# A change to a kernel

A Trainium2 kernel in raw Bass. Each change is traced through the code before it is run; then its result is given, and at the end why.

## The inputs

From the reference program:

~~~python
kernel_name = 'mk_prb_d1_jaxref_r4_a31bfd'
_drawn_inputs = setup_inputs
def setup_inputs(seed: int=0):
    np.random.seed(seed)
    _w = jnp.asarray
    def _L0_attn_setup():
        import jax, jax.numpy as jnp
        import numpy as np
        import math
        B, L, D_MODEL = (2, 512, 256)
        NUM_HEADS = 16
        FEATURE_DIM = 16
        HEAD_DIM = D_MODEL // NUM_HEADS
        EPS = 1e-12
        def taylor_exp(x):
            d = x.shape[-1]
            r2 = math.sqrt(2.0)
            rd = math.sqrt(d)
            rrd = math.sqrt(rd)
            x2 = (x[..., :, None] * x[..., None, :]).reshape(*x.shape[:-1], d * d) / r2
            ones = jnp.ones_like(x[..., :1])
            return jnp.concatenate([ones, x / rrd, x2 / rd], axis=-1)
        key = jax.random.key(seed)
        k0, k1, k2, k3, k4 = jax.random.split(key, 5)
        hidden_states = jax.random.normal(k0, (B, L, D_MODEL), dtype=jnp.float32)
        s = 1.0 / math.sqrt(D_MODEL)
        Wq = jax.random.normal(k1, (FEATURE_DIM * NUM_HEADS, D_MODEL), dtype=jnp.float32) * s
        Wk = jax.random.normal(k2, (FEATURE_DIM * NUM_HEADS, D_MODEL), dtype=jnp.float32) * s
        Wv = jax.random.normal(k3, (NUM_HEADS * HEAD_DIM, D_MODEL), dtype=jnp.float32) * s
        Wo = jax.random.normal(k4, (D_MODEL, NUM_HEADS * HEAD_DIM), dtype=jnp.float32) * s
        return {'hidden_states': hidden_states, 'Wq': Wq, 'Wk': Wk, 'Wv': Wv, 'Wo': Wo}
    _L0_attn_in = _L0_attn_setup()
    def _L0_ffn_setup():
        import jax, jax.numpy as jnp
        import numpy as np
        E = 8
        TOP_K = 2
        DIM = 256
        HID = 512
        key = jax.random.key(seed)
        k1, k2, k3, k4, k5 = jax.random.split(key, 5)
        s = 0.02
        x = jax.random.normal(k1, (2, 512, DIM), dtype=jnp.float32)
        Wg = jax.random.normal(k2, (DIM, E), dtype=jnp.float32) * s
        W1 = jax.random.normal(k3, (E, DIM, HID), dtype=jnp.float32) * s
        W2 = jax.random.normal(k4, (E, DIM, HID), dtype=jnp.float32) * s
        W3 = jax.random.normal(k5, (E, HID, DIM), dtype=jnp.float32) * s
        return {'x': x, 'Wg': Wg, 'W1': W1, 'W2': W2, 'W3': W3}
    _L0_ffn_in = _L0_ffn_setup()
    _d = {'L0_attn_hidden_states': _L0_attn_in['hidden_states'], 'L0_attn_Wq': _L0_attn_in['Wq'], 'L0_attn_Wk': _L0_attn_in['Wk'], 'L0_attn_Wv': _L0_attn_in['Wv'], 'L0_attn_Wo': _L0_attn_in['Wo'], 'L0_ffn_Wg': _L0_ffn_in['Wg'], 'L0_ffn_W1': _L0_ffn_in['W1'], 'L0_ffn_W2': _L0_ffn_in['W2'], 'L0_ffn_W3': _L0_ffn_in['W3']}
    _x0 = _d['L0_attn_hidden_states']
    _d['L0_attn_hidden_states'] = jax.random.normal(jax.random.fold_in(jax.random.key(seed), 1), (8, 512, 256), dtype=_x0.dtype)
    del _x0
    return _d
def setup_inputs(seed=0):
    import zlib
    import numpy as np
    out = dict(_drawn_inputs(seed))
    spreads = {}
    factors = {'L0_ffn_Wg': 3.884, 'L0_ffn_W1': 3.387, 'L0_ffn_W2': 3.356, 'L0_ffn_W3': 3.354}
    for name, (base, spread) in spreads.items():
        noise = np.random.default_rng([zlib.crc32(name.encode()), seed]).standard_normal(out[name].shape)
        drawn = base * np.exp(spread * noise) if base else spread * noise
        out[name] = jnp.asarray(drawn.astype(out[name].dtype))
    for name, factor in factors.items():
        out[name] = (out[name] * factor).astype(out[name].dtype)
    return out
~~~

## The kernel

This version passes the check below. Parts that the changes do not touch are left out, as marked.

~~~python
from contextlib import ExitStack
import concourse.bass as bass
from concourse import mybir
P = 128
NTOK = 4096
D = 256
NB = NTOK // P
NBATCH = 8
NE = 8
HID = 512
H = 16
NT = 2 * NB + NE - 1
NEG = -3.0e38
F32 = mybir.dt.float32
BF16 = mybir.dt.bfloat16
F32R = mybir.dt.float32r
I32 = mybir.dt.int32
U32 = mybir.dt.uint32
ALU = mybir.AluOpType
ACT = mybir.ActivationFunctionType
AX = mybir.AxisListType
class Program:
    def __init__(self, nc, ctx):
        self.nc, self.ctx = nc, ctx
        self.q = {e: [] for e in ("sync", "gpsimd", "scalar", "vector", "tensor")}
        self.sems, self.count, self.seen = {}, {}, {}
    def op(self, eng, fn, waits=(), inc=None, by=1):
        for w in waits:
            if w is None:
                continue
            name, value = w
            if self.seen.get((eng, name), 0) >= value:
                continue
            self.seen[(eng, name)] = value
            sem = self.sems[name]
            self.q[eng].append(lambda e, sem=sem, value=value: e.wait_ge(sem, value))
        if inc is None:
            self.q[eng].append(fn)
            return None
        if inc not in self.sems:
            self.sems[inc] = self.ctx.enter_context(self.nc.semaphore(inc))
            self.count[inc] = 0
        self.count[inc] += by
        sem = self.sems[inc]
        self.q[eng].append(lambda e, sem=sem: fn(e).then_inc(sem, by))
        return inc, self.count[inc]
    def dma(self, eng, fn, waits=(), inc=None):
        return self.op(eng, fn, waits, inc, 16)
    def run(self):
        with self.nc.Block() as block:
            for name in ("sync", "gpsimd", "scalar", "vector", "tensor"):
                def body(e, name=name):
                    for f in self.q[name]:
                        f(e)
                body.__name__ = name + "_body"
                {"sync": block.sync, "gpsimd": block.gpsimd, "scalar": block.scalar,
                 "vector": block.vector, "tensor": block.tensor}[name](body)
def build(nc, x, wqk, wv, wo, wg, w12, w3, out):
    with ExitStack() as ctx:
# ... lines 60 to 63 left out
        class Region:
            def __init__(self, lo, hi):
                self.at, self.hi = lo, hi
            def take(self, name, words, dt=F32, shape=None):
                lo, self.at = self.at, self.at + -(-words // 8) * 8
                assert self.at <= self.hi, (name, self.at, self.hi)
                n = words * 2 if dt == BF16 else words
                t = nc.alloc_sbuf_tensor_at(name, [P, n], dt, offset=org + 4 * lo)[:, :]
                if shape is None:
                    return t
                dims = "abcdef"[:len(shape)]
                return t.rearrange(f"p ({' '.join(dims)}) -> p {' '.join(dims)}", **dict(zip(dims, shape)))
# ... lines 76 to 79 left out
        trib = keep.take("trib", P // 2, BF16)
        onesb = keep.take("onesb", P // 2, BF16)
# ... lines 82 to 84 left out
        glist = keep.take("glist", 72, I32)
        Wg = keep.take("Wg", 16, F32, (2, NE))
        C0 = 1024
        A0 = room - 40960
        rw = Region(A0, room)
        W12h = rw.take("w12h", 16384, F32R, (NE * 4, HID))
        W12l = rw.take("w12l", 16384, F32R, (NE * 4, HID))
        B0 = rw.at
        W3 = rw.take("w3", 8192, F32, (NE * 4, D))
        psum = [ctx.enter_context(nc.psum_tensor(f"bank{i}", [P, 512], F32)) for i in range(8)]
        rb = Region(B0, room)
        XS = 4
        xa = rb.take("xa", XS * 1024, F32, (XS, 4, D))
        xb = rb.take("xb", XS * 1024, F32, (XS, 4, D))
        rc = Region(C0, A0)
        xTs = rc.take("xTs", 2048, F32, (2, 2, 512))
        st6 = rc.take("st6", 96, F32, (XS, 4, 6))
        mv = rc.take("mv", 32, F32, (XS, 4, 2))
        sm = rc.take("sm", 80, F32, (XS, 5, 4))
        iota_i = rc.take("iota_i", P, I32)
        iota = rc.take("iota", P)
        pid_i = rc.take("pid_i", 1, I32)
        pid = rc.take("pid", 1)
        L = rc.take("L", 256, F32, (NB, NE))
        eq = rc.take("eq", 256, F32, (NB, NE))
        oh = rc.take("oh", 512, F32, (2, NB, NE))
        m12 = rc.take("m12", 64, F32, (2, NB))
        ix = rc.take("ix", 32)
        Mb = rc.take("Mb", 128, BF16)
        rk = rc.take("rk", 33 * NE, F32, (NB + 1, NE))
        i8m = rc.take("i8m", NE)
        i128 = rc.take("i128", 32)
        cmp = rc.take("cmp", 72 * NE)
        tl = rc.take("tl", NE)
        end = rc.take("end", NE)
        base = rc.take("base", NE)
        sf = rc.take("sf", 64, F32, (2, NB))
        si = rc.take("si", 64, I32, (2, NB))
        abf = rc.take("abf", 128, F32, (2, 2, NB))
        ids = rc.take("ids", 32)
        tf = rc.take("tf", 72)
        RB = 8
        ohb = rc.take("ohb", RB * P, F32R, (RB, P))
        oha = rc.take("oha", RB * 72, F32R, (RB, 72))
        ST = 3
        stage = rc.take("stage", ST * 1024, F32, (ST, 2, HID))
        i8 = iota[:, 0:NE]
        t_ms = op("gpsimd", lambda e: e.memset(ones[:], 1.0), inc="c_ones")
        t_msb = op("gpsimd", lambda e: e.memset(onesb[:], 1.0), inc="c_onesb")
        t_id = op("gpsimd", lambda e: e.affine_select(
            out=ident[:], in_=ones[:], pattern=[[-1, P]], compare_op=ALU.is_equal, fill=0.0,
            base=0, channel_multiplier=1), [t_ms], "c_id")
        t_tri = op("gpsimd", lambda e: e.affine_select(
            out=tri[:], in_=ones[:], pattern=[[1, P]], compare_op=ALU.is_ge, fill=0.0,
            base=0, channel_multiplier=-1), [t_ms], "c_tri")
        t_trib = op("gpsimd", lambda e: e.affine_select(
            out=trib[:], in_=ones[:], pattern=[[1, P]], compare_op=ALU.is_gt, fill=0.0,
            base=0, channel_multiplier=-1), [t_ms], "c_trib")
        r_it = op("gpsimd", lambda e: e.iota(iota_i[:], pattern=[[1, P]], base=0, channel_multiplier=0), inc="c_iota")
        r_pi = op("gpsimd", lambda e: e.iota(pid_i[:, 0:1], pattern=[[0, 1]], base=0, channel_multiplier=1), inc="c_pid")
        xn_d = nc.dram_tensor("xn_scr", (NTOK, D), F32, kind="Internal").ap()
        xT_d = nc.dram_tensor("xt_scr", (P, 2, NTOK), F32, kind="Internal").ap()
        ys_d = nc.dram_tensor("ys_scr", (NT * P, D), F32, kind="Internal").ap()
        qk_d = nc.dram_tensor("qk_scr", (2, 2, 3, D, 512), BF16, kind="Internal").ap()
        xin = x.rearrange("(g t p) c -> g p t c", t=4, p=P)
        xno = xn_d.rearrange("(g t p) c -> g p t c", t=4, p=P)
        t_wg = dma("scalar", lambda e: e.dma_start(Wg[:], wg), inc="d_wg")
        t_xin, t_xno, t_st, t_mul, t_tr, t_ev, t_lg, t_xto, t_ws, t_wh, t_wl = ({} for _ in range(11))
        def load_x(g):
            t_xin[g] = dma("sync", lambda e: e.dma_start(xa[:, g % XS], xin[g]),
                           [t_mul.get(g - XS)], f"d_x{g % XS}")
        def load_w(n):
            t_ws[n] = dma("gpsimd", lambda e: e.dma_start(stage[:, n % ST], w12[:, 2 * n:2 * n + 2, :]),
                          [t_wl.get(n - ST)], f"d_ws{n % ST}")
        def split_w(n):
            t_wh[n] = op("scalar", lambda e: e.activation(W12h[:, 2 * n:2 * n + 2, :], stage[:, n % ST], ACT.Copy),
                         [t_ws[n]], "a_wh")
            t_wl[n] = op("vector", lambda e: e.tensor_tensor(
                W12l[:, 2 * n:2 * n + 2, :], stage[:, n % ST], W12h[:, 2 * n:2 * n + 2, :].bitcast(F32), ALU.subtract),
                [t_wh[n]], "v_wl")
        def stats(g):
            s = g % XS
            for t in range(4):
                t1 = op("vector", lambda e, t=t: e.bn_stats(st6[:, s, t, :], xa[:, s, t, :]), [t_xin[g]], "v_bn")
            for t in range(4):
                t1 = op("vector", lambda e, t=t: e.bn_aggr(mv[:, s, t, :], st6[:, s, t, :]), [t1], "v_ag")
            t1 = op("vector", lambda e: e.tensor_scalar(sm[:, s, 0, :], mv[:, s, :, 1], 1e-5, None, ALU.add), [t1], "v_ve")
            t_st[g] = op("scalar", lambda e: e.activation(sm[:, s, 1, :], sm[:, s, 0, :], ACT.Sqrt, scale=0.25), [t1], "a_sq")
        def norm_x(g):
            s = g % XS
            t1 = op("vector", lambda e: e.reciprocal(sm[:, s, 2, :], sm[:, s, 1, :]), [t_st[g]], "v_nt")
            t1 = op("vector", lambda e: e.scalar_tensor_tensor(
                sm[:, s, 3, :], sm[:, s, 0, :], 0.25, sm[:, s, 2, :], ALU.mult, ALU.mult), [t1], "v_nt")
            t1 = op("vector", lambda e: e.tensor_tensor(sm[:, s, 3, :], sm[:, s, 3, :], sm[:, s, 1, :], ALU.add), [t1], "v_nt")
            t1 = op("vector", lambda e: e.reciprocal(sm[:, s, 4, :], sm[:, s, 3, :]), [t1], "v_nt")
            for t in range(4):
                t_mul[g] = op("vector", lambda e, t=t: e.tensor_scalar(
                    xb[:, s, t, :], xa[:, s, t, :], mv[:, s, t, 0:1], sm[:, s, 4, t:t + 1],
                    ALU.subtract, ALU.mult), [t1, t_tr.get(g - XS), t_xno.get(g - XS)], "v_xn")
            if g + XS < 8:
                load_x(g + XS)
            t_xno[g] = dma("sync", lambda e: e.dma_start(xno[g], xb[:, g % XS]), [t_mul[g]], f"d_xn{g % XS}")
        def transpose_x(g):
            s = g % XS
            u = g % 2
            for k in range(2):
                for t in range(4):
                    t_tr[g] = op("tensor", lambda e, t=t, k=k: e.transpose(
                        psum[2 * u + k][:, t * P:(t + 1) * P], xb[:, s, t, k * P:(k + 1) * P], ident[:]),
                        [t_mul[g], t_id, t_ev.get(g - 2)], "p_xt")
                t_ev[g] = op("scalar", lambda e, k=k: e.activation(
                    xTs[:, u, k, :], psum[2 * u + k][:, :], ACT.Copy), [t_tr[g], t_xto.get(g - 2), t_lg.get(g - 2)], "a_xt")
            t_xto[g] = dma("sync", lambda e: e.dma_start(xT_d[:, :, g * 512:(g + 1) * 512], xTs[:, u]),
                           [t_ev[g]], f"d_xt{u}")
        def logits(g):
            for t in range(4):
                b = 4 * g + t
                for k in range(2):
                    t_lg[g] = op("tensor", lambda e, b=b, k=k, t=t: e.matmul(
                        psum[4][:, b * NE:(b + 1) * NE], xTs[:, g % 2, k, t * P:(t + 1) * P], Wg[:, k, :],
                        start=(k == 0), stop=(k == 1)), [t_ev[g], t_wg], "p_lg")
        for g in range(XS):
            load_x(g)
        for n in range(ST):
            load_w(n)
        stats(0)
        for g in range(8):
            if g + 1 < 8:
                if g + 1 < XS:
                    stats(g + 1)
            norm_x(g)
            if g + 1 < 8 and g + 1 >= XS:
                stats(g + 1)
            transpose_x(g)
            logits(g)
            for n in (2 * g, 2 * g + 1):
                split_w(n)
                if n + ST < 16:
                    load_w(n + ST)
        for i in range(2):
            t_w3 = dma("gpsimd", lambda e, i=i: e.dma_start(W3[:, 16 * i:16 * i + 16, :], w3[:, 16 * i:16 * i + 16, :]),
                       [t_tr[7], t_mul[7], *(t_xno[g] for g in range(4, 8))], "d_w3")
        t_w12 = [t_wh[15], t_wl[15]]
        def V(fn, waits=()):
            chain[0] = op("vector", fn, [chain[0], *waits], "v_rt")
            return chain[0]
        chain = [None]
        def bb(ap):
            return ap.unsqueeze(2).to_broadcast([P, NB, NE])
        def be(ap, n=NB):
            return ap.unsqueeze(1).to_broadcast([P, n, NE])
        V(lambda e: e.tensor_copy(iota[:], iota_i[:]), [r_it])
        V(lambda e: e.tensor_copy(pid[:, 0:1], pid_i[:, 0:1]), [r_pi])
        V(lambda e: e.tensor_scalar(i8m[:], i8, -8.0, None, ALU.add))
        V(lambda e: e.tensor_scalar(i128[:], iota[:, 0:32], 128.0, None, ALU.mult))
        V(lambda e: e.tensor_scalar(ids[:], i128[:], pid[:, 0:1], None, ALU.add))
        V(lambda e: e.tensor_copy(L[:], psum[4][:, 0:256].rearrange("p (b e) -> p b e", e=NE)), [t_lg[7]])
        for k in range(2):
            V(lambda e, k=k: e.tensor_reduce(m12[:, k, :], L[:], AX.X, ALU.max))
            V(lambda e, k=k: e.tensor_tensor(eq[:], L[:], bb(m12[:, k, :]), ALU.is_equal))
            V(lambda e: e.tensor_tensor(eq[:], eq[:], be(i8m[:]), ALU.mult))
            V(lambda e: e.tensor_reduce(ix[:], eq[:], AX.X, ALU.min))
            V(lambda e, k=k: e.tensor_tensor(oh[:, k], be(i8m[:]), bb(ix[:]), ALU.is_equal))
            if k == 0:
                V(lambda e: e.scalar_tensor_tensor(L[:], oh[:, 0], NEG, L[:], ALU.mult, ALU.add))
        t_M = V(lambda e: e.tensor_tensor(Mb[:].rearrange("p (b e) -> p b e", e=NE), oh[:, 0], oh[:, 1], ALU.add))
        t_rk = op("tensor", lambda e: e.matmul(psum[5][:, 0:256], trib[:], Mb[:], start=True, stop=False,
                                               skip_group_check=True), [t_M, t_trib, t_msb], "p_rk")
        for b in range(NB):
            n = NB - b
            t_rk = op("tensor", lambda e, b=b, n=n: e.matmul(
                psum[5][:, (b + 1) * NE:(NB + 1) * NE].rearrange("p (b e) -> p b e", e=NE), onesb[:],
                Mb[:, b * NE:(b + 1) * NE].unsqueeze(1).to_broadcast([P, n, NE]),
                start=False, stop=(b == NB - 1), skip_group_check=True), (), "p_rk")
        t_d = V(lambda e: e.tensor_tensor(wts[:, 1, :], m12[:, 1, :], m12[:, 0, :], ALU.subtract))
        t_ex = op("scalar", lambda e: e.activation(wts[:, 1, :], wts[:, 1, :], ACT.Exp), [t_d], "a_ex")
        V(lambda e: e.tensor_copy(rk[:], psum[5][:, 0:33 * NE].rearrange("p (b e) -> p b e", e=NE)), [t_rk])
        c32 = cmp[:, 0:256].rearrange("p (e i) -> p e i", e=NE)
        V(lambda e: e.tensor_tensor(c32, rk[:, NB, :].unsqueeze(2).to_broadcast([P, NE, 32]),
                                    i128[:].unsqueeze(1).to_broadcast([P, NE, 32]), ALU.is_gt))
        V(lambda e: e.tensor_reduce(tl[:], c32, AX.X, ALU.add))
        V(lambda e: e.tensor_copy(end[:, 0:1], tl[:, 0:1]))
        for i in range(1, NE):
            V(lambda e, i=i: e.tensor_tensor(end[:, i:i + 1], end[:, i - 1:i], tl[:, i:i + 1], ALU.add))
        V(lambda e: e.tensor_tensor(base[:], end[:], tl[:], ALU.subtract))
        V(lambda e: e.tensor_scalar(base[:], base[:], 128.0, None, ALU.mult))
        V(lambda e: e.tensor_tensor(rk[:, 0:NB, :], rk[:, 0:NB, :], be(base[:]), ALU.add))
        for k in range(2):
            V(lambda e, k=k: e.tensor_tensor(eq[:], oh[:, k], rk[:, 0:NB, :], ALU.mult))
            V(lambda e, k=k: e.tensor_reduce(sf[:, k, :], eq[:], AX.X, ALU.add))
        t_slots = V(lambda e: e.tensor_copy(slots[:], sf[:]))
        V(lambda e: e.tensor_scalar(si[:], slots[:], 7, None, ALU.logical_shift_right))
        V(lambda e: e.tensor_copy(abf[:, 0], si[:]))
        V(lambda e: e.tensor_scalar(si[:], slots[:], 127, None, ALU.bitwise_and))
        t_ab = V(lambda e: e.tensor_copy(abf[:, 1], si[:]))
        t_gl = {}
        for n in range(2 * NB):
            k, b = n % 2, n // 2
            op("vector", lambda e, n=n, k=k, b=b: e.tensor_scalar(
                oha[:, n % RB, :], iota[:, 0:72], abf[:, 0, k, b:b + 1], ids[:, b:b + 1], ALU.is_equal, ALU.mult),
                [t_ab, t_gl.get(n - RB)])
            t_b = op("vector", lambda e, n=n, k=k, b=b: e.tensor_scalar(
                ohb[:, n % RB, :], iota[:], abf[:, 1, k, b:b + 1], None, ALU.is_equal), (), "v_oh")
            t_gl[n] = op("tensor", lambda e, n=n: e.matmul(
                psum[6][:, 0:72], ohb[:, n % RB, :], oha[:, n % RB, :], start=(n == 0), stop=(n == 2 * NB - 1)),
                [t_b], "p_gl")
        t_list = op("vector", lambda e: e.tensor_copy(glist[:], psum[6][:, 0:72]), [t_gl[2 * NB - 1]], "v_gl")
        c72 = cmp[:].rearrange("p (t e) -> p t e", e=NE)
        V(lambda e: e.tensor_tensor(c72, iota[:, 0:72].unsqueeze(2).to_broadcast([P, 72, NE]),
                                    be(end[:], 72), ALU.is_ge))
        V(lambda e: e.tensor_reduce(tf[:], c72, AX.X, ALU.add))
        t_te = V(lambda e: e.tensor_scalar(texp[:], tf[:], 7.0, None, ALU.min))
        V(lambda e: e.tensor_scalar(wts[:, 0, :], wts[:, 1, :], 1.0, None, ALU.add), [t_ex])
        V(lambda e: e.reciprocal(wts[:, 0, :], wts[:, 0, :]))
        t_wts = V(lambda e: e.tensor_tensor(wts[:, 1, :], wts[:, 1, :], wts[:, 0, :], ALU.mult))
        rm = Region(C0, A0)
        GR = 5
        xg = rm.take("xg", GR * 256, F32, (GR, D))
# ... lines 303 to 308 left out
        t_g, t_xt, t_xh, t_xe, t_h, t_hh, t_si, t_mu, t_sp, t_se, t_y, t_ye, t_yd = ({} for _ in range(13))
        first = [t_list, t_wts, t_lg[7], t_xto[6], t_xto[7], t_w12[1], *(t_xno[g] for g in range(4, 8))]
        def gather(t):
            t_g[t] = dma("gpsimd", lambda e: e.indirect_dma_start(
                xg[:, t % GR, :], None, xn_d, bass.IndirectOffsetOnAxis(glist[:, t:t + 1].bitcast(U32), 0)),
                first + [t_xt.get(t - GR)], f"d_g{t % GR}")
        def x_transpose(t):
            for k in range(2):
                t_xt[t] = op("tensor", lambda e, k=k: e.transpose(
                    psum[4][:, k * P:(k + 1) * P], xg[:, t % GR, k * P:(k + 1) * P], ident[:]),
                    [t_g[t], t_xe.get(t - 1), t_list], "p_gt")
            src = psum[4][:, 0:256].rearrange("p (k n) -> p k n", k=2)
            t_xh[t] = op("scalar", lambda e: e.activation(xgh[:, t % 2], src, ACT.Copy),
                         [t_xt[t], t_h.get(t - 2)], "a_gt")
            t_xe[t] = op("vector", lambda e: e.tensor_tensor(xgl[:, t % 2], src, xgh[:, t % 2].bitcast(F32), ALU.subtract),
                         [t_xh[t], t_h.get(t - 2)], "v_gt")
        ev = {}
        def get_expert(t):
            def load(e):
                ev[t] = e.value_load(texp[0:1, t:t + 1], min_val=0, max_val=NE - 1)
            op("tensor", load, [t_te])
        def up(t, m):
            tok = t_hh if m == 0 else t_h
            free = t_si if m == 0 else t_mu
            for k in range(2):
                for n, (a, w) in enumerate(((xgh, W12h), (xgh, W12l), (xgl, W12h))):
                    tok[t] = op("tensor", lambda e, k=k, a=a, w=w, n=n: e.matmul(
                        psum[2 * (t % 2) + m][:, :], a[:, t % 2, k, :], w[:, bass.ds(ev[t] * 4 + (2 * k + m), 1), :],
                        start=(k == 0 and n == 0), stop=(k == 1 and n == 2)),
                        [t_xe[t], t_xh[t], *t_w12, free.get(t - 2)], "p_h" if m == 0 else "p_g")
        def glu(t):
            t_si[t] = op("scalar", lambda e: e.activation(hs[:, t % 2, :], psum[2 * (t % 2)][:, :], ACT.Silu),
                         [t_hh[t], t_mu.get(t - 2), t_list], "a_si")
            t_mu[t] = op("vector", lambda e: e.tensor_tensor(ss[:, t % 2, :], psum[2 * (t % 2) + 1][:, :],
                                                            hs[:, t % 2, :], ALU.mult),
                         [t_si[t], t_h[t], t_sp.get(t - 2)], "v_mu")
        def s_transpose(t):
            for k in range(4):
                t_sp[t] = op("tensor", lambda e, k=k: e.transpose(
                    psum[5][:, k * P:(k + 1) * P], ss[:, t % 2, k * P:(k + 1) * P], ident[:]),
                    [t_mu[t], t_se.get(t - 1)], "p_st")
            t_se[t] = op("scalar", lambda e: e.activation(sT[:, t % 2, :], psum[5][:, :], ACT.Copy),
                         [t_sp[t], t_y.get(t - 2)], "a_st")
        def down(t):
            for k in range(4):
                t_y[t] = op("tensor", lambda e, k=k: e.matmul(
                    psum[6 + t % 2][:, 0:256], sT[:, t % 2, k * P:(k + 1) * P],
                    W3[:, bass.ds(ev[t] * 4 + k, 1), :], start=(k == 0), stop=(k == 3)),
                    [t_se[t], t_ye.get(t - 2), t_w3], "p_y")
            t_ye[t] = op("vector", lambda e: e.tensor_copy(yo[:, t % 3, :], psum[6 + t % 2][:, 0:256]),
                         [t_y[t], t_yd.get(t - 3)], "v_y")
            t_yd[t] = dma("sync", lambda e: e.dma_start(ys_d[t * P:(t + 1) * P, :], yo[:, t % 3, :]),
                          [t_ye[t]], f"d_y{t % 3}")
# ... lines 362 to 382 left out
        HA = 17
        HP = 32
        ra = Region(C0, room)
        QK = ra.take("QK", 16384, BF16, (2, 2, H, 512))
        T = ra.take("T", 2 * 5120, F32, (2, 10, 512))
# ... lines 388 to 392 left out
        pre = ra.take("pre", 3 * 272, F32, (3, H, HA))
# ... lines 394 to 396 left out
        yn = ra.take("yn", 1024, F32, (4, D))
# ... lines 398 to 408 left out
        WQ, WV, WO = 0, 512, 768
        PARTS = ((0, 0), (0, 1), (1, 0))
# ... lines 411 to 420 left out
        done = {}
        def bank():
            misc[0] += 1
            return misc[0] % 2
        t_sc, t_qkr, t_qkw, t_vev, t_cs, t_av, t_sqr, t_mask = ({} for _ in range(8))
# ... lines 426 to 429 left out
        ys = (yTh, yTl)
        def get_x(b):
            t_ld[b] = dma("sync", lambda e: e.dma_start(xw[:], xT_d[:, :, b * 512:(b + 1) * 512]),
                          [t_xs.get(b - 1)] + moe_done, "d_xw")
            th = op("scalar", lambda e: e.activation(xTh[:], xw[:], ACT.Copy), [t_ld[b], t_xl.get(b - 1)], "a_xs")
            t_xs[b] = op("vector", lambda e: e.tensor_tensor(xTl[:], xw[:], xTh[:].bitcast(F32), ALU.subtract),
                         [th, t_xl.get(b - 1)], "v_xs")
# ... lines 437 to 459 left out
        QP = (0, 0, 1, 1, 0, 2)
        KP = (0, 1, 0, 1, 2, 0)
        def qk_read(b):
            n = nsp[0]
            for w, parts in ((0, QP), (1, KP)):
                for slot, a in enumerate(parts):
                    t_qkr[b] = dma("sync", lambda e, w=w, slot=slot, a=a: e.dma_start(
                        QK[16 * slot:16 * slot + 16, b % 2, w, :, :],
                        qk_d[b % 2, w, a].rearrange("(h d) n -> d h n", d=16)),
                        [t_qkw[n - 1], t_qkw[n - 2], t_sc.get((b - 2, 7))], f"d_qr{b % 2}")
        def v_chunk(b, i2):
            m = bank()
            for j in range(2):
                i = 2 * i2 + j
                for k in range(2):
                    for q, (a, w_) in enumerate(PARTS):
                        t = op("tensor", lambda e, i=i, j=j, k=k, a=a, w_=w_, q=q: e.matmul(
                            psum[6 + m][:, j * 256:(j + 1) * 256], xs[a][:, k, i * P:(i + 1) * P],
                            ws[w_][:, k, WV:WV + 256], start=(k == 0 and q == 0), stop=(k == 1 and q == 2)),
                            [mfree[m], t_wal, t_xs[b]], "p_v")
            if i2 == 1:
                t_xl[b] = t
            for j in range(2):
                i = 2 * i2 + j
                t_vev[(b, i)] = op("scalar", lambda e, i=i, j=j: e.activation(
                    vau[:, b % 2, i, :, 0:16],
                    psum[6 + m][:, j * 256:(j + 1) * 256].rearrange("p (h c) -> p h c", c=16), ACT.Copy),
                    [t, t_one, t_av.get((b - 2, 3)), t_cs.get((b - 2, 3))], "a_v")
            mfree[m] = t_vev[(b, 2 * i2 + 1)]
        def prefix(b):
            v = vau[:, b % 2]
            t = op("gpsimd", lambda e: e.tensor_copy(pre[:, 0], v[:, 0, :, 0:HA]),
                   [t_vev[(b, 3)], t_cs.get((b - 1, 3))], "g_pre")
            for i in (1, 2):
                t = op("gpsimd", lambda e, i=i: e.tensor_tensor(pre[:, i], pre[:, i - 1], v[:, i, :, 0:HA], ALU.add),
                       [t], "g_pre")
            done[("pre", b)] = t
        def cs_chunk(b, i):
            m = bank()
            o = psum[6 + m][:, 0:272].rearrange("p (h c) -> p h c", c=HA)
            t = op("tensor", lambda e: e.matmul(o, tri[:], vau[:, b % 2, i, :, 0:HA],
                                                start=True, stop=(i == 0)), [mfree[m], t_vev[(b, 3)], t_tri], "p_cs")
            if i:
                t = op("tensor", lambda e: e.matmul(o, ones[:], pre[:, i - 1],
                                                    start=False, stop=True), [done[("pre", b)]], "p_cs")
            t_cs[(b, i)] = t
            t_cse[(b, i)] = op("scalar", lambda e: e.activation(cs[:, b % 2, i, :], psum[6 + m][:, 0:272], ACT.Copy),
                               [t, done.get(("yr", b - 2))], "a_cs")
            mfree[m] = t_cse[(b, i)]
# ... lines 509 to 560 left out
        def untranspose(b, qd):
            n = 4 * b + qd
            m = bank()
            for i in range(4):
                t = op("tensor", lambda e, i=i: e.transpose(
                    psum[6 + m][:, i * P:(i + 1) * P], yw[:, n % 2, i * P:(i + 1) * P], ident[:]),
                    [mfree[m], done[("yw", n)]], "p_yw")
            done[("ywt", n)] = t
            o = yr[:, :, qd * 68:(qd + 1) * 68].rearrange("p i (h c) -> p i h c", c=HA)
            c = cs[:, b % 2, :, qd * 68:(qd + 1) * 68].rearrange("p i (h c) -> p i h c", c=HA)
            mfree[m] = op("vector", lambda e: e.tensor_tensor(
                o, psum[6 + m][:, :].rearrange("p (i h c) -> p i h c", i=4, c=HP)[:, :, :, 0:HA], c, ALU.add),
                [t, t_cse[(b, 3)], done.get(("yn", b - 1))], "v_yr")
            if qd == 3:
                done[("yr", b)] = mfree[m]
        def norm(b):
            y4 = yr.rearrange("p i (h c) -> p i h c", c=HA)
            t = op("vector", lambda e: e.tensor_scalar(rd[:], y4[:, :, :, 16], 2e-12, None, ALU.add),
                   [done[("yr", b)], done.get(("yn", b - 1))], "v_rd")
            t = op("vector", lambda e: e.reciprocal(rd[:], rd[:]), [t], "v_rd")
            done[("yn", b)] = op("gpsimd", lambda e: e.tensor_tensor(
                yn.rearrange("p i (h c) -> p i h c", c=16), y4[:, :, :, 0:16],
                rd[:].unsqueeze(3).to_broadcast([P, 4, H, 16]), ALU.mult),
                [t, done.get(("ytp", b - 1))], "g_yn")
        def yt_chunk(b, k):
            m = bank()
            for i in range(4):
                t = op("tensor", lambda e, i=i: e.transpose(
                    psum[6 + m][:, i * P:(i + 1) * P], yn[:, i, k * P:(k + 1) * P], ident[:]),
                    [mfree[m], done[("yn", b)]], "p_yt")
            done[("ytp", b)] = t
            th = op("scalar", lambda e: e.activation(yTh[:, k, :], psum[6 + m][:, :], ACT.Copy),
                    [t, done.get(("o", b - 1))], "a_yt")
            done[("yte", b, k)] = mfree[m] = op("vector", lambda e: e.tensor_tensor(
                yTl[:, k, :], psum[6 + m][:, :], yTh[:, k, :].bitcast(F32), ALU.subtract),
                [th, done.get(("o", b - 1))], "v_yt")
        xres = x.rearrange("(b i p) c -> b p i c", i=4, p=P)
        ores = out.rearrange("(b i p) c -> b p i c", i=4, p=P)
        def load_residual(b):
            done[("xr", b)] = dma("sync", lambda e: e.dma_start(xr[:], xres[b]), [done.get(("fin", b - 1))] + moe_done, "d_xr")
        t_ya = {}
        def gather_y(b, i):
            n = 4 * b + i
            for k in range(2):
                t_ya[n] = dma("gpsimd", lambda e, k=k: e.indirect_dma_start(
                    ya[:, n % 2, k, :], None, ys_d,
                    bass.IndirectOffsetOnAxis(slots[:, k, n:n + 1].bitcast(U32), 0)),
                    [*moe_done, t_slots, done.get(("ya", n - 2))], f"d_ya{n % 2}")
        def add_y(b, i):
            n = 4 * b + i
            for k in range(2):
                done[("xr", b)] = op("vector", lambda e, k=k: e.scalar_tensor_tensor(
                    xr[:, i, :], ya[:, n % 2, k, :], wts[:, k, n:n + 1], xr[:, i, :], ALU.mult, ALU.add),
                    [done[("xr", b)], t_ya[n]], "v_xr")
            done[("ya", n)] = done[("xr", b)]
        def o_chunk(b, i2):
            m = bank()
            for j in range(2):
                i = 2 * i2 + j
                for k in range(2):
                    for q, (a, w_) in enumerate(PARTS):
                        t = op("tensor", lambda e, i=i, j=j, k=k, a=a, w_=w_, q=q: e.matmul(
                            psum[6 + m][:, j * 256:(j + 1) * 256], ys[a][:, k, i * P:(i + 1) * P],
                            ws[w_][:, k, WO:WO + 256], start=(k == 0 and q == 0), stop=(k == 1 and q == 2)),
                            [mfree[m], done[("yte", b, 0)], done[("yte", b, 1)]], "p_o")
            mfree[m] = op("vector", lambda e: e.tensor_tensor(
                ob[:, 2 * i2:2 * i2 + 2, :], psum[6 + m][:, :].rearrange("p (i c) -> p i c", i=2),
                xr[:, 2 * i2:2 * i2 + 2, :], ALU.add), [t, done[("xr", b)], done.get(("out", b - 1))], "v_o")
            if i2 == 1:
                done[("o", b)] = t
                done[("fin", b)] = mfree[m]
                done[("out", b)] = dma("sync", lambda e: e.dma_start(ores[b], ob[:]), [mfree[m]], "d_out")
        def plan(b):
            front, back = [[] for _ in range(8)], [[] for _ in range(8)]
            if b:
                o = b - 1
                front[0] += [lambda: load_residual(o), lambda: gather_y(o, 0)]
                front[1] += [lambda: gather_y(o, 1)]
                back[1] += [lambda: add_y(o, 0)]
                front[2] += [lambda: gather_y(o, 2)]
                back[2] += [lambda: add_y(o, 1)]
                front[3] += [lambda: gather_y(o, 3)]
                back[3] += [lambda: add_y(o, 2), lambda: yt_chunk(o, 0)]
                front[4] += [lambda: yt_chunk(o, 1)]
                back[4] += [lambda: add_y(o, 3)]
                front[5] += [lambda: o_chunk(o, 0)]
                front[6] += [lambda: o_chunk(o, 1)]
            if b + 1 < NBATCH:
                u = b + 1
                for c in range(4):
                    (front if c < 3 else back)[c if c < 3 else 2].append(lambda c=c: qk_chunk(u, c))
                back[3] += [lambda: qk_read(u)]
                back[4] += [lambda: v_chunk(u, 0)]
                back[5] += [lambda: v_chunk(u, 1), lambda: prefix(u)]
                back[6] += [lambda: cs_chunk(u, 0), lambda: cs_chunk(u, 1)]
                back[7] += [lambda: cs_chunk(u, 2), lambda: cs_chunk(u, 3)]
                if u + 1 < NBATCH:
                    back[6] += [lambda: get_x(u + 1)]
            return front, back
        get_x(0)
        for c in range(4):
# ... lines 662 to 707 left out
def kernel(L0_attn_hidden_states, L0_attn_Wq, L0_attn_Wk, L0_attn_Wv, L0_attn_Wo,
# ... lines 709 to 712 left out
    def rows(a):
        a = np.asarray(a)
        return a.reshape(2, P, a.shape[1]).transpose(1, 0, 2)
# ... lines 716 to 728 left out
    args = [nc.dram_tensor(k, v.shape, mybir.dt.from_np(v.dtype), kind="ExternalInput").ap()
            for k, v in arrays.items()]
    args.append(nc.dram_tensor("out", (NTOK, D), F32, kind="ExternalOutput").ap())
# ... lines 732 to 735 left out
~~~

## The check

Each version is built for the chip and then run in the instruction-level simulator with its race detector on. The run must end, and the outputs must be finite and agree with the reference within bounds. A version can fail by a data race, a semaphore race, a deadlock, NaN or inf, wrong values, a read of memory that it has not written, or a refusal by the build. The simulator fills memory that was never written with NaN and refuses most reads of bytes that still belong to an earlier tile. The race detector takes semaphore waits and drains, with what follows from them, as order. Queue order serves between TensorE's matmuls and transposes, except in the row-tile case below; on another engine it does not order a compute instruction's write after an earlier compute instruction's read, whatever the distance. It also counts as data races, when nothing orders them, two engines on one PSUM bank and 32-partition quadrant, reads included; two matmuls from different row tiles of one tiling mode into one bank and quadrant; and two Pool instructions in which different Q7 cores both read or both write the same 16 partitions, the cores being counted from each operand's start partition. A wait on an engine's compute instruction covers its earlier compute instructions. Most reads of SBUF or PSUM bytes last written under another tensor's name are refused, padding included.

## Change 1, to the kernel above

~~~diff
--- before.py
+++ after.py
@@ -103,8 +103,8 @@
         sm = rc.take("sm", 80, F32, (XS, 5, 4))
         iota_i = rc.take("iota_i", P, I32)
         iota = rc.take("iota", P)
-        pid_i = rc.take("pid_i", 1, I32)
-        pid = rc.take("pid", 1)
+        ids_i = rc.take("ids_i", 32, I32)
+        ge8 = rc.take("ge8", 64, F32, (NE, NE))
         L = rc.take("L", 256, F32, (NB, NE))
         eq = rc.take("eq", 256, F32, (NB, NE))
         oh = rc.take("oh", 512, F32, (2, NB, NE))
@@ -123,11 +123,12 @@
         abf = rc.take("abf", 128, F32, (2, 2, NB))
         ids = rc.take("ids", 32)
         tf = rc.take("tf", 72)
-        RB = 8
-        ohb = rc.take("ohb", RB * P, F32R, (RB, P))
-        oha = rc.take("oha", RB * 72, F32R, (RB, 72))
         ST = 3
+        rl = Region(rc.at, A0)
         stage = rc.take("stage", ST * 1024, F32, (ST, 2, HID))
+        ohb = rl.take("ohb", 2048, F32R, (2, 2, 4, P))
+        oha = rl.take("oha", 2 * 576, F32, (2, 2, 4, 72))
+        ohi = rl.take("ohi", 2 * 576, F32R, (2, 2, 4, 72))
         i8 = iota[:, 0:NE]
         t_ms = op("gpsimd", lambda e: e.memset(ones[:], 1.0), inc="c_ones")
         t_msb = op("gpsimd", lambda e: e.memset(onesb[:], 1.0), inc="c_onesb")
@@ -141,13 +142,15 @@
             out=trib[:], in_=ones[:], pattern=[[1, P]], compare_op=ALU.is_gt, fill=0.0,
             base=0, channel_multiplier=-1), [t_ms], "c_trib")
         r_it = op("gpsimd", lambda e: e.iota(iota_i[:], pattern=[[1, P]], base=0, channel_multiplier=0), inc="c_iota")
-        r_pi = op("gpsimd", lambda e: e.iota(pid_i[:, 0:1], pattern=[[0, 1]], base=0, channel_multiplier=1), inc="c_pid")
+        r_id = op("gpsimd", lambda e: e.iota(ids_i[:], pattern=[[512, 8], [1, 4]], base=0, channel_multiplier=4), inc="c_ids")
         xn_d = nc.dram_tensor("xn_scr", (NTOK, D), F32, kind="Internal").ap()
         xT_d = nc.dram_tensor("xt_scr", (P, 2, NTOK), F32, kind="Internal").ap()
         ys_d = nc.dram_tensor("ys_scr", (NT * P, D), F32, kind="Internal").ap()
         qk_d = nc.dram_tensor("qk_scr", (2, 2, 3, D, 512), BF16, kind="Internal").ap()
-        xin = x.rearrange("(g t p) c -> g p t c", t=4, p=P)
-        xno = xn_d.rearrange("(g t p) c -> g p t c", t=4, p=P)
+        xin = x.rearrange("(g p t) c -> g p t c", t=4, p=P)
+        xno = xn_d.rearrange("(g p t) c -> g p t c", t=4, p=P)
+        def by_token(ap):
+            return ap.rearrange("q (p t) -> q t p", t=4)
         t_wg = dma("scalar", lambda e: e.dma_start(Wg[:], wg), inc="d_wg")
         t_xin, t_xno, t_st, t_mul, t_tr, t_ev, t_lg, t_xto, t_ws, t_wh, t_wl = ({} for _ in range(11))
         def load_x(g):
@@ -193,7 +196,7 @@
                         psum[2 * u + k][:, t * P:(t + 1) * P], xb[:, s, t, k * P:(k + 1) * P], ident[:]),
                         [t_mul[g], t_id, t_ev.get(g - 2)], "p_xt")
                 t_ev[g] = op("scalar", lambda e, k=k: e.activation(
-                    xTs[:, u, k, :], psum[2 * u + k][:, :], ACT.Copy), [t_tr[g], t_xto.get(g - 2), t_lg.get(g - 2)], "a_xt")
+                    by_token(xTs[:, u, k, :]), psum[2 * u + k][:, :].rearrange("q (t p) -> q t p", t=4), ACT.Copy), [t_tr[g], t_xto.get(g - 2), t_lg.get(g - 2)], "a_xt")
             t_xto[g] = dma("sync", lambda e: e.dma_start(xT_d[:, :, g * 512:(g + 1) * 512], xTs[:, u]),
                            [t_ev[g]], f"d_xt{u}")
         def logits(g):
@@ -201,8 +204,45 @@
                 b = 4 * g + t
                 for k in range(2):
                     t_lg[g] = op("tensor", lambda e, b=b, k=k, t=t: e.matmul(
-                        psum[4][:, b * NE:(b + 1) * NE], xTs[:, g % 2, k, t * P:(t + 1) * P], Wg[:, k, :],
+                        psum[4][:, b * NE:(b + 1) * NE], by_token(xTs[:, g % 2, k, :])[:, t, :], Wg[:, k, :],
                         start=(k == 0), stop=(k == 1)), [t_ev[g], t_wg], "p_lg")
+        def V(fn, waits=()):
+            chain[0] = op("vector", fn, [chain[0], *waits], "v_rt")
+            return chain[0]
+        chain = [None]
+        def bb(ap, n=NB):
+            return ap.unsqueeze(2).to_broadcast([P, n, NE])
+        def be(ap, n=NB):
+            return ap.unsqueeze(1).to_broadcast([P, n, NE])
+        V(lambda e: e.tensor_copy(iota[:], iota_i[:]), [r_it])
+        V(lambda e: e.tensor_copy(ids[:], ids_i[:]), [r_id])
+        V(lambda e: e.tensor_scalar(i8m[:], i8, -8.0, None, ALU.add))
+        V(lambda e: e.tensor_scalar(i128[:], iota[:, 0:32], 128.0, None, ALU.mult))
+        V(lambda e: e.tensor_tensor(ge8[:], bb(i8, NE), be(i8, NE), ALU.is_ge))
+        def top_two(b0, b1):
+            n = b1 - b0
+            l, q = L[:, b0:b1], eq[:, b0:b1]
+            V(lambda e: e.tensor_copy(l, psum[4][:, b0 * NE:b1 * NE].rearrange("p (b e) -> p b e", e=NE)),
+              [t_lg[b1 // 4 - 1]])
+            for k in range(2):
+                V(lambda e, k=k: e.tensor_reduce(m12[:, k, b0:b1], l, AX.X, ALU.max))
+                V(lambda e, k=k: e.tensor_tensor(q, l, bb(m12[:, k, b0:b1], n), ALU.is_equal))
+                V(lambda e: e.tensor_tensor(q, q, be(i8m[:], n), ALU.mult))
+                V(lambda e: e.tensor_reduce(ix[:, b0:b1], q, AX.X, ALU.min))
+                V(lambda e, k=k: e.tensor_tensor(oh[:, k, b0:b1], be(i8m[:], n), bb(ix[:, b0:b1], n), ALU.is_equal))
+                if k == 0:
+                    V(lambda e: e.scalar_tensor_tensor(l, oh[:, 0, b0:b1], NEG, l, ALU.mult, ALU.add))
+            t_M = V(lambda e: e.tensor_tensor(Mb[:, b0 * NE:b1 * NE].rearrange("p (b e) -> p b e", e=NE),
+                                              oh[:, 0, b0:b1], oh[:, 1, b0:b1], ALU.add))
+            t_rk = op("tensor", lambda e: e.matmul(
+                psum[5][:, b0 * NE:b1 * NE], trib[:], Mb[:, b0 * NE:b1 * NE], start=(b0 == 0), stop=False,
+                skip_group_check=True), [t_M, t_trib, t_msb], "p_rk")
+            for b in range(b0, b1):
+                t_rk = op("tensor", lambda e, b=b: e.matmul(
+                    psum[5][:, (b + 1) * NE:(NB + 1) * NE].rearrange("p (b e) -> p b e", e=NE), onesb[:],
+                    Mb[:, b * NE:(b + 1) * NE].unsqueeze(1).to_broadcast([P, NB - b, NE]),
+                    start=False, stop=(b == NB - 1), skip_group_check=True), (), "p_rk")
+            return t_rk
         for g in range(XS):
             load_x(g)
         for n in range(ST):
@@ -221,41 +261,13 @@
                 split_w(n)
                 if n + ST < 16:
                     load_w(n + ST)
+            if g == 5:
+                top_two(0, 20)
         for i in range(2):
             t_w3 = dma("gpsimd", lambda e, i=i: e.dma_start(W3[:, 16 * i:16 * i + 16, :], w3[:, 16 * i:16 * i + 16, :]),
                        [t_tr[7], t_mul[7], *(t_xno[g] for g in range(4, 8))], "d_w3")
         t_w12 = [t_wh[15], t_wl[15]]
-        def V(fn, waits=()):
-            chain[0] = op("vector", fn, [chain[0], *waits], "v_rt")
-            return chain[0]
-        chain = [None]
-        def bb(ap):
-            return ap.unsqueeze(2).to_broadcast([P, NB, NE])
-        def be(ap, n=NB):
-            return ap.unsqueeze(1).to_broadcast([P, n, NE])
-        V(lambda e: e.tensor_copy(iota[:], iota_i[:]), [r_it])
-        V(lambda e: e.tensor_copy(pid[:, 0:1], pid_i[:, 0:1]), [r_pi])
-        V(lambda e: e.tensor_scalar(i8m[:], i8, -8.0, None, ALU.add))
-        V(lambda e: e.tensor_scalar(i128[:], iota[:, 0:32], 128.0, None, ALU.mult))
-        V(lambda e: e.tensor_scalar(ids[:], i128[:], pid[:, 0:1], None, ALU.add))
-        V(lambda e: e.tensor_copy(L[:], psum[4][:, 0:256].rearrange("p (b e) -> p b e", e=NE)), [t_lg[7]])
-        for k in range(2):
-            V(lambda e, k=k: e.tensor_reduce(m12[:, k, :], L[:], AX.X, ALU.max))
-            V(lambda e, k=k: e.tensor_tensor(eq[:], L[:], bb(m12[:, k, :]), ALU.is_equal))
-            V(lambda e: e.tensor_tensor(eq[:], eq[:], be(i8m[:]), ALU.mult))
-            V(lambda e: e.tensor_reduce(ix[:], eq[:], AX.X, ALU.min))
-            V(lambda e, k=k: e.tensor_tensor(oh[:, k], be(i8m[:]), bb(ix[:]), ALU.is_equal))
-            if k == 0:
-                V(lambda e: e.scalar_tensor_tensor(L[:], oh[:, 0], NEG, L[:], ALU.mult, ALU.add))
-        t_M = V(lambda e: e.tensor_tensor(Mb[:].rearrange("p (b e) -> p b e", e=NE), oh[:, 0], oh[:, 1], ALU.add))
-        t_rk = op("tensor", lambda e: e.matmul(psum[5][:, 0:256], trib[:], Mb[:], start=True, stop=False,
-                                               skip_group_check=True), [t_M, t_trib, t_msb], "p_rk")
-        for b in range(NB):
-            n = NB - b
-            t_rk = op("tensor", lambda e, b=b, n=n: e.matmul(
-                psum[5][:, (b + 1) * NE:(NB + 1) * NE].rearrange("p (b e) -> p b e", e=NE), onesb[:],
-                Mb[:, b * NE:(b + 1) * NE].unsqueeze(1).to_broadcast([P, n, NE]),
-                start=False, stop=(b == NB - 1), skip_group_check=True), (), "p_rk")
+        t_rk = top_two(20, NB)
         t_d = V(lambda e: e.tensor_tensor(wts[:, 1, :], m12[:, 1, :], m12[:, 0, :], ALU.subtract))
         t_ex = op("scalar", lambda e: e.activation(wts[:, 1, :], wts[:, 1, :], ACT.Exp), [t_d], "a_ex")
         V(lambda e: e.tensor_copy(rk[:], psum[5][:, 0:33 * NE].rearrange("p (b e) -> p b e", e=NE)), [t_rk])
@@ -263,9 +275,8 @@
         V(lambda e: e.tensor_tensor(c32, rk[:, NB, :].unsqueeze(2).to_broadcast([P, NE, 32]),
                                     i128[:].unsqueeze(1).to_broadcast([P, NE, 32]), ALU.is_gt))
         V(lambda e: e.tensor_reduce(tl[:], c32, AX.X, ALU.add))
-        V(lambda e: e.tensor_copy(end[:, 0:1], tl[:, 0:1]))
-        for i in range(1, NE):
-            V(lambda e, i=i: e.tensor_tensor(end[:, i:i + 1], end[:, i - 1:i], tl[:, i:i + 1], ALU.add))
+        V(lambda e: e.tensor_tensor(ge8[:], ge8[:], be(tl[:], NE), ALU.mult))
+        V(lambda e: e.tensor_reduce(end[:], ge8[:], AX.X, ALU.add))
         V(lambda e: e.tensor_tensor(base[:], end[:], tl[:], ALU.subtract))
         V(lambda e: e.tensor_scalar(base[:], base[:], 128.0, None, ALU.mult))
         V(lambda e: e.tensor_tensor(rk[:, 0:NB, :], rk[:, 0:NB, :], be(base[:]), ALU.add))
@@ -277,18 +288,28 @@
         V(lambda e: e.tensor_copy(abf[:, 0], si[:]))
         V(lambda e: e.tensor_scalar(si[:], slots[:], 127, None, ALU.bitwise_and))
         t_ab = V(lambda e: e.tensor_copy(abf[:, 1], si[:]))
-        t_gl = {}
-        for n in range(2 * NB):
-            k, b = n % 2, n // 2
-            op("vector", lambda e, n=n, k=k, b=b: e.tensor_scalar(
-                oha[:, n % RB, :], iota[:, 0:72], abf[:, 0, k, b:b + 1], ids[:, b:b + 1], ALU.is_equal, ALU.mult),
-                [t_ab, t_gl.get(n - RB)])
-            t_b = op("vector", lambda e, n=n, k=k, b=b: e.tensor_scalar(
-                ohb[:, n % RB, :], iota[:], abf[:, 1, k, b:b + 1], None, ALU.is_equal), (), "v_oh")
-            t_gl[n] = op("tensor", lambda e, n=n: e.matmul(
-                psum[6][:, 0:72], ohb[:, n % RB, :], oha[:, n % RB, :], start=(n == 0), stop=(n == 2 * NB - 1)),
-                [t_b], "p_gl")
-        t_list = op("vector", lambda e: e.tensor_copy(glist[:], psum[6][:, 0:72]), [t_gl[2 * NB - 1]], "v_gl")
+        t_gl, t_a, t_i = {}, {}, {}
+        for c in range(8):
+            u = c % 2
+            ab = abf[:, :, :, 4 * c:4 * c + 4]
+            for k in range(2):
+                op("vector", lambda e, c=c, u=u, k=k, ab=ab: e.tensor_tensor(
+                    oha[:, u, k], iota[:, 0:72].unsqueeze(1).to_broadcast([P, 4, 72]),
+                    ab[:, 0, k].unsqueeze(2).to_broadcast([P, 4, 72]), ALU.is_equal),
+                    [t_ab, t_gl.get(c - 2), t_wl[15], t_lg[7], t_xto[6], t_xto[7]])
+                t_a[c] = op("vector", lambda e, c=c, u=u, k=k, ab=ab: e.tensor_tensor(
+                    ohb[:, u, k], iota[:].unsqueeze(1).to_broadcast([P, 4, P]),
+                    ab[:, 1, k].unsqueeze(2).to_broadcast([P, 4, P]), ALU.is_equal), (), "v_oh")
+                t_i[c] = op("gpsimd", lambda e, c=c, u=u, k=k: e.tensor_tensor(
+                    ohi[:, u, k], oha[:, u, k], ids[:, 4 * c:4 * c + 4].unsqueeze(2).to_broadcast([P, 4, 72]), ALU.mult),
+                    [t_a[c], t_gl.get(c - 2)], "g_oh")
+            for k in range(2):
+                for b in range(4):
+                    t_gl[c] = op("tensor", lambda e, c=c, u=u, k=k, b=b: e.matmul(
+                        psum[6][:, 0:72], ohb[:, u, k, b, :], ohi[:, u, k, b, :],
+                        start=(c == 0 and k == 0 and b == 0), stop=(c == 7 and k == 1 and b == 3)),
+                        [t_a[c], t_i[c]], "p_gl")
+        t_list = op("vector", lambda e: e.tensor_copy(glist[:], psum[6][:, 0:72]), [t_gl[7]], "v_gl")
         c72 = cmp[:].rearrange("p (t e) -> p t e", e=NE)
         V(lambda e: e.tensor_tensor(c72, iota[:, 0:72].unsqueeze(2).to_broadcast([P, 72, NE]),
                                     be(end[:], 72), ALU.is_ge))
@@ -488,11 +509,11 @@
             mfree[m] = t_vev[(b, 2 * i2 + 1)]
         def prefix(b):
             v = vau[:, b % 2]
-            t = op("gpsimd", lambda e: e.tensor_copy(pre[:, 0], v[:, 0, :, 0:HA]),
-                   [t_vev[(b, 3)], t_cs.get((b - 1, 3))], "g_pre")
+            t = op("vector", lambda e: e.tensor_copy(pre[:, 0], v[:, 0, :, 0:HA]),
+                   [t_vev[(b, 3)], t_cs.get((b - 1, 3))], "v_pre")
             for i in (1, 2):
-                t = op("gpsimd", lambda e, i=i: e.tensor_tensor(pre[:, i], pre[:, i - 1], v[:, i, :, 0:HA], ALU.add),
-                       [t], "g_pre")
+                t = op("vector", lambda e, i=i: e.tensor_tensor(pre[:, i], pre[:, i - 1], v[:, i, :, 0:HA], ALU.add),
+                       [t], "v_pre")
             done[("pre", b)] = t
         def cs_chunk(b, i):
             m = bank()
@@ -578,10 +599,10 @@
             t = op("vector", lambda e: e.tensor_scalar(rd[:], y4[:, :, :, 16], 2e-12, None, ALU.add),
                    [done[("yr", b)], done.get(("yn", b - 1))], "v_rd")
             t = op("vector", lambda e: e.reciprocal(rd[:], rd[:]), [t], "v_rd")
-            done[("yn", b)] = op("gpsimd", lambda e: e.tensor_tensor(
+            done[("yn", b)] = op("vector", lambda e: e.tensor_tensor(
                 yn.rearrange("p i (h c) -> p i h c", c=16), y4[:, :, :, 0:16],
                 rd[:].unsqueeze(3).to_broadcast([P, 4, H, 16]), ALU.mult),
-                [t, done.get(("ytp", b - 1))], "g_yn")
+                [t, done.get(("ytp", b - 1))], "v_yn")
         def yt_chunk(b, k):
             m = bank()
             for i in range(4):
@@ -594,8 +615,8 @@
             done[("yte", b, k)] = mfree[m] = op("vector", lambda e: e.tensor_tensor(
                 yTl[:, k, :], psum[6 + m][:, :], yTh[:, k, :].bitcast(F32), ALU.subtract),
                 [th, done.get(("o", b - 1))], "v_yt")
-        xres = x.rearrange("(b i p) c -> b p i c", i=4, p=P)
-        ores = out.rearrange("(b i p) c -> b p i c", i=4, p=P)
+        xres = x.rearrange("(b p i) c -> b p i c", i=4, p=P)
+        ores = out.rearrange("(b p i) c -> b p i c", i=4, p=P)
         def load_residual(b):
             done[("xr", b)] = dma("sync", lambda e: e.dma_start(xr[:], xres[b]), [done.get(("fin", b - 1))] + moe_done, "d_xr")
         t_ya = {}
@@ -620,7 +641,7 @@
                 for k in range(2):
                     for q, (a, w_) in enumerate(PARTS):
                         t = op("tensor", lambda e, i=i, j=j, k=k, a=a, w_=w_, q=q: e.matmul(
-                            psum[6 + m][:, j * 256:(j + 1) * 256], ys[a][:, k, i * P:(i + 1) * P],
+                            psum[6 + m][:, j * 256:(j + 1) * 256], by_token(ys[a][:, k, :])[:, i, :],
                             ws[w_][:, k, WO:WO + 256], start=(k == 0 and q == 0), stop=(k == 1 and q == 2)),
                             [mfree[m], done[("yte", b, 0)], done[("yte", b, 1)]], "p_o")
             mfree[m] = op("vector", lambda e: e.tensor_tensor(
@@ -640,11 +661,12 @@
                 front[2] += [lambda: gather_y(o, 2)]
                 back[2] += [lambda: add_y(o, 1)]
                 front[3] += [lambda: gather_y(o, 3)]
-                back[3] += [lambda: add_y(o, 2), lambda: yt_chunk(o, 0)]
-                front[4] += [lambda: yt_chunk(o, 1)]
+                back[3] += [lambda: add_y(o, 2)]
+                front[4] += [lambda: yt_chunk(o, 0)]
                 back[4] += [lambda: add_y(o, 3)]
-                front[5] += [lambda: o_chunk(o, 0)]
-                front[6] += [lambda: o_chunk(o, 1)]
+                front[5] += [lambda: yt_chunk(o, 1)]
+                front[6] += [lambda: o_chunk(o, 0)]
+                front[7] += [lambda: o_chunk(o, 1)]
             if b + 1 < NBATCH:
                 u = b + 1
                 for c in range(4):
~~~

### Trace

1. The diff in order.
- `pid_i`/`pid` go; `ids_i` (32 words) and `ge8` (64 words) come in region `rc`.
- The 8-deep `ohb`/`oha` rings become two slots each, plus `ohi`, in `rl`, laid over `stage`.
- `r_pi` becomes `r_id` (semaphore `c_ids`, pattern 8x4, channel step 4).
- `xin`/`xno` become `(g p t)`; `by_token` is added, and used on the `xTs` write and the `logits` lhsT.
- Routing helpers and constants move before the main loop. `top_two(b0, b1)` reads psum[4] and writes `L`, `eq`, `m12`, `oh`, `ix`, `Mb`, psum[5].
- `top_two(0, 20)` runs after g == 5, and `top_two(20, NB)` after the loop.
- `end` comes from `ge8` and one reduction.
- The list build runs in 8 chunks; Pool makes `ohi` (semaphore `g_oh`); TensorE writes psum[6].
- `prefix` and the `yn` multiply move from Pool to Vector (`v_pre`, `v_yn`).
- `xres`/`ores` and the `o_chunk` lhsT take the new token order; `plan` moves yt and o chunks one step later.

2. Space. `rc` up to `tf` adds to 5120 words, so `rl` starts at 1024 + 5120 = 6144. `ohb` 2048, `oha` 1152 and `ohi` 1152 end at 10496; `stage` ends at 9216. The old layout ended at 6064 + 1600 + 3072 = 10736. The new one ends lower, below the same `A0`, so no assert fires.

3. Does the token order hold together? Block b = 4g+t, partition p is now token 512g + 4p + t. The transpose puts it at PSUM column t*128+p, and the activation stores it at column 4p+t, so `xT_d` stays in token order. `by_token(...)[:, t, :]` picks columns 4p+t again. `ids` at (g,t) is 512g + t + 4p: for b = 21, p = 3 it is 2560 + 1 + 12 = 2573, the same token. `xno` writes row 512g+4p+t, hence `xn_d` is natural and the gather by `glist` is right. In `o_chunk`, natural columns 4p+i meet `xr[:, i]` loaded `(b p i)` and `slots[:, k, 4b+i]`. Consistent.

4. Rank sums in psum[5]. First call: the trib matmul covers columns 0..159 with start=True, which clears the bank's bits. The b = 0 matmul then covers columns 8..263, overwriting 160..263 where bits are clear, adding elsewhere. Through b = 19, all later blocks hold their prefix. Second call: trib on columns 160..255 with start=False adds; b = 20..31 add; column block 32 is the total. No second start clears anything. The values are right.

5. Reads of psum[4] in the first `top_two`. The Vector copy reads `psum[4][:, 0:160]` and waits `[t_lg[b1 // 4 - 1]]` = `t_lg[4]`. Each `logits(g)` adds 8 to `p_lg`, so this is a wait for 40. The call sits after `logits(5)`, whose eight matmuls write psum[4] columns 160..191 and take `p_lg` from 41 to 48. Bytes differ, yet bank and all four quadrants are the same. What orders the copy after `logits(5)`?

6. Candidates on Vector before the copy: `norm_x(5)` waits `t_tr[1]` and `t_xno[1]`; `stats(6)` waits its input; `split_w(10)` and `split_w(11)` wait `a_wh`. The scalar work behind `a_wh` includes `t_ev[5]`, which itself waited only `t_tr[5]`, `t_lg[3]` and a DMA. `logits(5)` starts after `t_ev[5]`, so it runs beside `split_w`. The V chain holds only constants. None of these reaches `p_lg` 48.

7. The opposite direction: could `logits(5)` be ordered after the copy? It sits ahead of the trib matmul, which carries the `t_M` wait, so it does not wait for Vector. `logits(6)` does sit behind that wait and is ordered. Only `logits(5)` and the copy are loose. The Trainium skill's PSUM page says TensorE writing while VectorE reads one bank and quadrant is a collision even on disjoint columns. This is an unordered pair on every schedule. The old code waited `t_lg[7]` for its single copy, with no matmul into bank 4 left pending.

8. The second call: `t_lg[7]` is the last logits, so its copy is clean. psum[5] is only read by Vector after the final `t_rk`.

9. Overlay on `stage`. The first `oha` write waits `t_ab`, `t_wl[15]`, `t_lg[7]` and both xto. `t_wl[15]` follows `t_wh[15]`, hence every stage load and read has ended. `ohb` is written on Vector behind the same waits.

10. Ring reuse. At c = 2, Vector rewrites `oha[:, 0]` after `t_gl[0]`. Those matmuls waited `t_i[0]`, so Pool's read is over. Pool rewrites `ohi[:, 0]` after `t_gl[0]` too. Pool reads `ids`, complete long before through the chain. At c = 7 the last matmul has stop=True and `glist` waits `t_gl[7]`. Pool has no PSUM operand.

11. `ge8[e,i]` is 1 where e >= i; times `tl[i]` and summed over i gives the inclusive sum, matching the old serial loop.

12. Moved attention work. `prefix` waits `t_vev[(b, 3)]` and `t_cs` of b-1, and chains on `v_pre`; `cs_chunk` waits `done[("pre", b)]`. `yn` waits `v_rd` and `ytp`. The delayed chunks keep `done[("yte", ...)]` before `o_chunk`; o_chunk(o,1) at front[7] precedes the next residual load. Parts of attend are left out and stay unjudged.

13. Weighing: values, space and overlay reuse hold. The one fault is in bank 4: the Vector copy of blocks 0..19 waits for `p_lg` 40 while `logits(5)` may still be writing the bank. It does not depend on data, and it occurs in the routing phase before anything later could go wrong. The forecast is a data race by PSUM bank conflict.

Verdict before the run: it fails with a data race (chance of passing: 6 in 100).

### Result

The version failed with a data race.

~~~text
PsumBankConflict: PSUM bank conflict (core 0): DVE READ(bank4) and the earlier PE WRITE(bank4) both use PSUM bank 4, partitions 0-31, and nothing orders them: the earlier instruction is PE instruction #96 and engine DVE is only synchronized with PE instructions through #88.
Prior Instruction I-5000 :  PE Matmult out=[dt.float32@bank4_set+184:[[512, 128], [1, 8]]] in=[dt.float32@Wg_58_set+8:[[16, 128], [1, 8]], dt.float32@xTs_64_set+1539:[[2048, 128], [4, 128]]] start_tensor_calc=False stop_tensor_calc=True tile_size=(128, 128) tile_position=(0, 0)  update:S[p_lg]++1
Current Instruction I-3382 : DVE TensorCopy wait:S[p_lg]>=40 out=[dt.float32@L_72_set:[[256, 128], [1, 160]]] in=[dt.float32@bank4_set:[[512, 128], [1, 160]]]  update:S[v_rt]++1
~~~

## Trying a fix

Step 5 found this, and steps 6 and 7 hold. PE instruction #96, the write at `bank4_set+184`, is `logits(5)`'s block 23; the DVE copy's `S[p_lg]>=40` covers PE only through #88. The repair must wait for every bank 4 matmul already queued, here `p_lg` 48.

~~~diff
--- before.py
+++ after.py
@@ -224,5 +224,5 @@
             l, q = L[:, b0:b1], eq[:, b0:b1]
             V(lambda e: e.tensor_copy(l, psum[4][:, b0 * NE:b1 * NE].rearrange("p (b e) -> p b e", e=NE)),
-              [t_lg[b1 // 4 - 1]])
+              [t_lg[max(t_lg)]])
             for k in range(2):
                 V(lambda e, k=k: e.tensor_reduce(m12[:, k, b0:b1], l, AX.X, ALU.max))
~~~

When the first `top_two` is built, `t_lg` ends at key 5, so its copy waits for 48; the second still waits for 64. `logits(6)` stays behind the trib matmul and its `t_M` wait, so no bank 4 write remains loose. No deadlock follows: `logits(5)` needs only `t_ev[5]` and `t_wg`, neither behind that copy. Space is unchanged. The remaining risk is a later fault in the overlay or in the shifted attention chunks, partly left out. Chance of passing: 87 in 100.

The patched version passed the check.

The run confirms that waiting for 48 orders the copy after `logits(5)`; the patched version was not run on a chip. It cures the fault and gives up the overlap of the copy, and of the Vector work behind it, with `logits(5)`. One reading in the try is false: "covers PE only through #88". The wait for 40 reaches #80, and the eight transposes of g = 5 (#81 to #88) are covered through `t_ev[5]` and `a_wh`. The 48 is owed only where the call stands: `top_two(0, 20)` called at `g == 4`, before `logits(5)` is queued, would do with its wait for 40.

## Why change 1 failed

Order between TensorE and VectorE in PSUM is owed per bank and 32-partition quadrant, not per byte; the rule is in the check and on the Trainium skill's PSUM page. A chip would be harmed if the two overlap: that page gives `PSUM_COLLISION` and mostly wrong data for the reader, disjoint columns included. Before the change a single copy waited for `t_lg[7]`, the last matmul into bank 4 in that phase.

The trace in hindsight. The forecast before the run was right. Step 5 decided it, and steps 6 and 7 rightly find no order either way. The recounts in steps 2 and 3 match: 5120 words up to `tf`, ends at 10496, 9216 and the old 10736, and token 2573 for block 21, partition 3. The failing run settles only the bank 4 pair. The patched version keeps the token order, the `stage` overlay, the `oha`/`ohi` reuse and the Vector `prefix`, and passes with them. Step 12 leaves parts of attend unjudged because their lines are left out.

To carry over. When a PSUM copy that waited for all matmuls is split and moved between them, check that its wait covers every matmul already queued into that bank and quadrant, not just those that write the columns it reads, and that every later one is ordered after the copy, as `logits(6)` is here.
